# A change to a kernel

A Trainium2 kernel in Tile for eight cores. Each change is traced through the code before it is run; then its result is given, and at the end why.

## The inputs

From the reference program:

~~~python
kernel_name = 'mk_xattn_seq_d1_seqx_r4_5ea32c'
_drawn_inputs = setup_float32
def setup_float32(seed: int=0):
    np.random.seed(seed)
    _w = jnp.asarray
    def _rec_inputs():
        import jax
        import jax.numpy as jnp
        _rk = jax.random.key(0)
        x = -0.000125 + 0.9999 * jax.random.normal(jax.random.fold_in(_rk, 1), (32, 128, 1024), jnp.float32)
        _lenS = 128 - jax.random.randint(jax.random.fold_in(_rk, 7), (32,), 0, max(1, 128 // 4) + 1, jnp.int32)
        _lenS2 = 128 - jax.random.randint(jax.random.fold_in(_rk, 8), (32,), 0, max(1, 128 // 4) + 1, jnp.int32)
        _ctx_4096P = jax.random.normal(jax.random.fold_in(_rk, 11), (32, 16, 1024), jnp.float32)
        _ctx_4096c = jax.random.dirichlet(jax.random.fold_in(_rk, 511), 0.3 * jnp.ones((16,), jnp.float32), (32, 128))
        _ctx_4096t = jnp.einsum('bsk,bkd->bsd', _ctx_4096c, _ctx_4096P)
        _ctx_4096t = _ctx_4096t * jax.lax.rsqrt(jnp.mean(jnp.square(_ctx_4096t)) + 1e-12) * 0.953939
        ctx_4096 = -1.52775e-05 + 0.999936 * (_ctx_4096t + 0.3 * jax.random.normal(jax.random.fold_in(_rk, 611), (32, 128, 1024), jnp.float32))
        return (x, ctx_4096)
    x, ctx_4096 = _rec_inputs()
    def _L0_xattn_setup():
        import jax, jax.numpy as jnp
        import numpy as np
        NUM_HEADS = 8
        EPS = 1e-05
        def _conv1x1(W, b, t):
            return jnp.einsum('oc,bcl->bol', W, t) + b[None, :, None]
        key = jax.random.key(0)
        ks = jax.random.split(key, 12)
        B, C, E, L = (16, 128, 128, 1024)
        s = lambda k, shape, sc=1.0: jax.random.normal(k, shape, dtype=jnp.float32) * sc
        return {'x': s(ks[0], (B, E, L)), 'y': s(ks[1], (B, C, L)), 'Wq': s(ks[2], (E, C), 0.02), 'bq': jnp.zeros((E,), jnp.float32), 'Wk': s(ks[3], (E, C), 0.02), 'bk': jnp.zeros((E,), jnp.float32), 'Wv': s(ks[4], (E, E), 0.02), 'bv': jnp.zeros((E,), jnp.float32), 'Wo': s(ks[5], (E, E), 0.02), 'bo': jnp.zeros((E,), jnp.float32), 'gn_w': jnp.ones((E,), jnp.float32), 'gn_b': jnp.zeros((E,), jnp.float32)}
    _L0_xattn_all = _L0_xattn_setup()
    _L0_xattn_in = {k: v for k, v in _L0_xattn_all.items() if k in ('Wq', 'bq', 'Wk', 'bk', 'Wv', 'bv', 'Wo', 'bo', 'gn_w', 'gn_b')}
    del _L0_xattn_all
    return {'x': x, 'ctx_4096': ctx_4096, 'L0_xattn_Wq': _L0_xattn_in['Wq'], 'L0_xattn_bq': _L0_xattn_in['bq'], 'L0_xattn_Wk': _L0_xattn_in['Wk'], 'L0_xattn_bk': _L0_xattn_in['bk'], 'L0_xattn_Wv': _L0_xattn_in['Wv'], 'L0_xattn_bv': _L0_xattn_in['bv'], 'L0_xattn_Wo': _L0_xattn_in['Wo'], 'L0_xattn_bo': _L0_xattn_in['bo'], 'L0_xattn_gn_w': _L0_xattn_in['gn_w'], 'L0_xattn_gn_b': _L0_xattn_in['gn_b']}
def setup_float32(seed=0):
    import zlib
    import numpy as np
    out = dict(_drawn_inputs(seed))
    spreads = {'L0_xattn_bq': (0.0, 0.575),
     'L0_xattn_bk': (0.0, 0.575),
     'L0_xattn_bv': (0.0, 0.678),
     'L0_xattn_bo': (0.0, 0.1),
     'L0_xattn_gn_w': (1.0, 0.2),
     'L0_xattn_gn_b': (0.0, 0.1)}
    factors = {'ctx_4096': 4.089, 'L0_xattn_Wq': 2.903, 'L0_xattn_Wk': 2.724}
    for name, (base, spread) in spreads.items():
        noise = np.random.default_rng([zlib.crc32(name.encode()), seed]).standard_normal(out[name].shape)
        drawn = base * np.exp(spread * noise) if base else spread * noise
        out[name] = jnp.asarray(drawn.astype(out[name].dtype))
    for name, factor in factors.items():
        out[name] = (out[name] * factor).astype(out[name].dtype)
    return out
def setup_inputs():
    return {k: jnp.asarray(v).astype(jnp.bfloat16) for k, v in setup_float32(0).items()}
~~~

## The kernel

This version passes the check below.

~~~python
import ml_dtypes
import numpy as np
import concourse.bass as bass
import concourse.tile as tile
from concourse import mybir
from concourse.libnrt import PhysicalAddress
from concourse.replica_groups import logical_to_physical_core_id, get_dma_mask_from_physical
ALL = ("core_a", "core_b", "hbm")
FP = mybir.dt.float32
BF = mybir.dt.bfloat16
ALU = mybir.AluOpType
ACTF = mybir.ActivationFunctionType
ENG = mybir.EngineType
NB = 4
L = 1024
E = 128
EPS = 1e-5
ALLC, LO, HI = (0, L), (0, L // 2), (L // 2, L)
PIECES = [
    [[(0, LO)], [(0, HI)], [(1, LO)], [(1, HI)], [(4, LO), (4, HI), (2, LO), (2, HI)], [(5, ALLC), (6, ALLC)], [(3, ALLC)], [(7, ALLC)]],
    [[(0, ALLC)], [(1, ALLC)], [(4, ALLC), (2, ALLC)], [(5, ALLC), (6, ALLC)], [(3, ALLC)], [(7, ALLC)]],
    [[(0, ALLC)], [(1, ALLC), (4, ALLC), (2, ALLC)], [(5, ALLC), (6, ALLC)], [(3, ALLC)], [(7, ALLC)]],
    [[(0, ALLC)], [(1, ALLC), (4, ALLC), (2, ALLC)], [(5, ALLC), (6, ALLC), (3, ALLC)], [(7, ALLC)]],
]
DELAY = {6: 1, 5: 2, 3: 2, 7: 3}
def input_shard_spec():
    return {"x": (ALL, None, None), "ctx_4096": (ALL, None, None)}
def kernel(tc, ins, outs):
    nc = tc.nc
    x, y = ins["x"], ins["ctx_4096"]
    w = {k: ins["L0_xattn_" + k][:] for k in ("Wq", "bq", "Wk", "bk", "Wv", "bv", "Wo", "bo", "gn_w", "gn_b")}
    out = outs[0]
    PE, DVE, ACT = nc.tensor, nc.vector, nc.scalar
    head = np.arange(E) // 16
    table = np.where(head[:, None] == head[None, :], 0.0, -1e30)
    table = nc.inline_tensor(table.astype(ml_dtypes.bfloat16), name="head_mask")
    with (
        tc.sbuf_pool(name="const", bufs=1) as cp,
        tc.sbuf_pool(name="data", bufs=1) as dp,
        tc.sbuf_pool(name="work", bufs=2) as wp,
        tc.psum_pool(name="ps", bufs=1) as pp,
    ):
        land = {(r, j): dp.tile([E, L], BF, name=f"land{r}_{j}") for r in range(1, 8) for j in range(NB)}
        ob = [dp.tile([E, L], BF, name=f"ob{j}") for j in range(NB)]
        xs = [dp.tile([E, L], BF, name=f"x{j}") for j in range(NB)]
        ys = [[dp.tile([E, 512], BF, name=f"y{j}_{h}") for h in range(2)] for j in range(NB)]
        def load_y(eng, j, h):
            eng.dma_start(out=ys[j][h][:], in_=y[j][:, h * 512 : (h + 1) * 512])
        diff = cp.tile([E, E], mybir.dt.int32, name="diff")
        nc.gpsimd.iota(diff[:], pattern=[[1, E]], base=0, channel_multiplier=-1)
        ident = cp.tile([E, E], BF, name="ident")
        mask = cp.tile([E, E], BF, name="mask")
        wraw = {k: cp.tile([E, E], BF, name=k) for k in ("Wq", "Wk", "Wv", "Wo")}
        bqb = cp.tile([E, E], BF, name="bqb")
        bkb = cp.tile([E, E], BF, name="bkb")
        cols = cp.tile([E, 4], BF, name="cols")
        load_y(nc.sync, 0, 0)
        load_y(nc.sync, 0, 1)
        nc.sync.dma_start(out=wraw["Wk"][:], in_=w["Wk"])
        nc.sync.dma_start(out=xs[0][:], in_=x[0])
        nc.gpsimd.dma_start(out=bkb[:], in_=w["bk"].partition_broadcast(E))
        nc.gpsimd.dma_start(out=bqb[:], in_=w["bq"].partition_broadcast(E))
        for k in ("Wq", "Wo", "Wv"):
            nc.sync.dma_start(out=wraw[k][:], in_=w[k])
        nc.gpsimd.dma_start(out=mask[:], in_=table[:])
        for i, k in enumerate(("bv", "bo", "gn_w", "gn_b")):
            nc.gpsimd.dma_start(out=cols[:, i : i + 1], in_=w[k][:, None])
        bv, bo, gnw, gnb = (cols[:, i : i + 1] for i in range(4))
        ACT.preload_act_table_set("natural_log_exp_and_others")
        for j in range(1, NB):
            for h in range(2):
                load_y(nc.sync, j, h)
            nc.sync.dma_start(out=xs[j][:], in_=x[j])
        pid = nc.sync.partition_id()
        zero = nc.const_aps.tensor(0.0, [E, 1], FP).bitcast(BF)[:, 0:1]
        DVE.tensor_scalar(ident[:], diff[:], 0, None, ALU.is_equal)
        avg = cp.tile([E, E], FP, name="avg")
        DVE.memset(avg[:], 1.0 / (E * L))
        xT = [cp.tile([E, 8, 130], BF, name=f"xT{i}") for i in range(2)]
        yT = [cp.tile([E, 8, 130], BF, name=f"yT{i}") for i in range(2)]
        for t in yT + xT:
            DVE.memset(t[:, :, 128:130], 1.0)
        idle = cp.tile([E, 128], BF, name="idle")
        wqT = cp.tile([E, E], FP, name="wqT")
        wkT = cp.tile([E, E], FP, name="wkT")
        wvT = cp.tile([E, E], BF, name="wvT")
        woT = cp.tile([E, E], BF, name="woT")
        lbk = cp.tile([1, E], BF, name="lbk")
        gxs = [cp.tile([E, 130], BF, name=f"gxs{i}") for i in range(2)]
        gvs = [cp.tile([E, 130], BF, name=f"gvs{i}") for i in range(2)]
        B = [{} for _ in range(NB)]
        def wtr(k, o, tag, eng):
            tp = pp.tile([E, E], BF, tag=tag, name="tp")
            PE.transpose(tp[:], wraw[k][:], ident[:])
            ACT.copy(o[:], tp[:]) if eng is ACT else DVE.tensor_copy(o[:], tp[:])
        def tr(j, k, ts, tag):
            ps = B[j][k, ts] = pp.tile([E, len(ts), E], BF, tag=tag, bufs=2 if tag == "t" else 1, name=k + "p")
            for i, t in enumerate(ts):
                src = ys[j][t // 4][:, (t % 4) * 128 : (t % 4 + 1) * 128] if k == "y" else xs[j][:, t * 128 : (t + 1) * 128]
                PE.transpose(ps[:, i, :], src, ident[:])
        def trev(j, k, ts, on_act):
            o = (yT if k == "y" else xT)[j % 2][:, ts[0] : ts[-1] + 1, 0:128]
            i = B[j][k, ts][:]
            ACT.copy(o, i) if on_act else DVE.tensor_copy(o, i)
        def gram(j, k, ts=range(8)):
            if ts[0] == 0:
                B[j]["g" + k] = pp.tile([E, 130], FP, tag="g" + k, name="g" + k)
            s = (yT if k == "y" else xT)[j % 2]
            for t in ts:
                PE.matmul(B[j]["g" + k][:], s[:, t, 0:128], s[:, t, :], start=t == 0, stop=t == 7)
        def gyev(j):
            g = B[j]["gys"] = wp.tile([E, 130], FP, name="gys")
            DVE.tensor_copy(g[:], B[j]["gy"][:])
        def kt(j):
            t = B[j]["tp"] = pp.tile([E, E], FP, tag="gy", name="tkp")
            PE.matmul(t[:], B[j]["gys"][:, 0:128], wkT[:], start=True, stop=True)
        def bqs(j):
            b = B[j]["bs"] = wp.tile([E, E], FP, name="bs")
            ACT.activation(b[:], bqb[:], ACTF.Copy, scale=B[j]["gys"][:, 128:129])
        def ktev(j):
            t = B[j]["ts"] = wp.tile([E, E], FP, name="tks")
            DVE.scalar_tensor_tensor(t[:], bkb[:], B[j]["gys"][:, 128:129], B[j]["tp"][:], ALU.mult, ALU.add)
        def scores(j):
            sp = B[j]["sp"] = pp.tile([E, E], FP, tag="S", name="sp")
            PE.matmul(sp[:], bqb[0:1, :], lbk[:], start=True, stop=False)
            PE.matmul(sp[:], B[j]["bs"][:], wkT[:], start=False, stop=False)
            PE.matmul(sp[:], wqT[:], B[j]["ts"][:], start=False, stop=True)
        def rowmax(j):
            ms = B[j]["ms"] = wp.tile([E, E], FP, name="ms")
            nmax = B[j]["nmax"] = wp.tile([E, 1], FP, name="nmax")
            DVE.tensor_tensor_reduce(ms[:], B[j]["sp"][:], mask[:], -1.0 / float(E) ** 0.5, 3e38, ALU.add, ALU.min, nmax[:])
        def expo(j):
            ex = B[j]["ex"] = wp.tile([E, E], BF, name="ex")
            den = B[j]["den"] = wp.tile([E, 1], FP, name="den")
            ACT.activation(ex[:], B[j]["ms"][:], ACTF.Exp, bias=B[j]["nmax"][:], scale=-1.0, accum_out=den[:])
        def won_(j):
            won = B[j]["won"] = wp.tile([E, E], BF, name="won")
            rden = wp.tile([E, 1], FP, name="rden")
            DVE.reciprocal(rden[:], B[j]["den"][:])
            DVE.tensor_scalar(won[:], woT[:], rden[:], None, ALU.mult)
        def gxev(j):
            B[j]["gxs"] = gxs[j % 2]
            ACT.copy(gxs[j % 2][:, 0:129], B[j]["gx"][:, 0:129])
        def gdiag(j):
            gd = wp.tile([E, E], FP, name="gd")
            dg = B[j]["dg"] = wp.tile([E, 1], FP, name="dg")
            DVE.tensor_tensor_reduce(gd[:], B[j]["gx"][:, 0:128], ident[:], 1.0, EPS * L, ALU.mult, ALU.add, dg[:])
        def gxv(j):
            g = B[j]["gxv"] = pp.tile([E, E], FP, tag="gx", name="gxv")
            PE.matmul(g[:], B[j]["gxs"][:, 0:128], wvT[:], start=True, stop=True)
        def gxvev(j):
            g = B[j]["gxvs"] = wp.tile([E, E], BF, name="gxvs")
            ACT.copy(g[:], B[j]["gxv"][:])
        def gvv(j):
            g = B[j]["gvv"] = pp.tile([E, 130], FP, tag="gx", name="gvv")
            PE.matmul(g[:, 0:128], wvT[:], B[j]["gxvs"][:], start=True, stop=True, skip_group_check=True)
            PE.matmul(g[:, 128:129], wvT[:], B[j]["gxs"][:, 128:129], start=True, stop=True, skip_group_check=True)
        def gvvev(j):
            B[j]["gvs"] = gvs[j % 2]
            DVE.tensor_copy(gvs[j % 2][:, 0:129], B[j]["gvv"][:, 0:129])
        def vpre(j):
            vp = B[j]["vp"] = pp.tile([E, E], FP, tag="V", name="vp")
            for i in range(2):
                PE.matmul(vp[:], wvT[:], B[j]["gxs"][:, 0:128], start=i == 0, stop=False, skip_group_check=True)
            cs = B[j]["cs"] = pp.tile([E, 8], FP, tag="gx", name="cs")
            PE.matmul(cs[:, 0:2], ident[:], B[j]["gxs"][:, 128:130], start=True, stop=False, skip_group_check=True)
        def xcols(j, h):
            return xs[j][:].rearrange("p (q h c) -> h p q c", q=2, h=2)[h]
        def resid(j, hs=(0, 1)):
            B[j].setdefault("op", {})
            for h in hs:
                op = pp.tile([E, 2, 256], FP, tag=f"op{h}", name=f"op{h}")
                PE.matmul(op[:], ident[:], xcols(j, h), start=True, stop=False, skip_group_check=True)
                B[j]["op"][h] = op
        def p1(j):
            p = B[j]["p1"] = pp.tile([E, E], FP, tag="S", name="p1")
            PE.matmul(p[:], B[j]["ex"][:], B[j]["won"][:], start=True, stop=True)
        def p1ev(j):
            p1s = B[j]["p1s"] = wp.tile([E, E], BF, name="p1s")
            ACT.copy(p1s[:], B[j]["p1"][:])
        def stat(j):
            cs, gvs, p1s = B[j]["cs"], B[j]["gvs"], B[j]["p1s"]
            PE.matmul(cs[:, 0:2], p1s[:], gvs[:, 128:130], start=False, stop=True, skip_group_check=True)
            PE.matmul(B[j]["vp"][:], gvs[:, 0:128], p1s[:], start=False, stop=True, skip_group_check=True)
            m = B[j]["mp"] = pp.tile([E, E], FP, tag="S", name="mp")
            PE.matmul(m[:], wraw["Wv"][:], p1s[:], start=True, stop=True)
        def mev(j):
            mt = B[j]["mt"] = wp.tile([E, E], BF, name="mt")
            ACT.copy(mt[:], B[j]["mp"][:])
        def mx(j):
            for h in range(2):
                PE.matmul(B[j]["op"][h][:], B[j]["mt"][:], xcols(j, h), start=False, stop=True, skip_group_check=True)
        def sums(j):
            cs = B[j]["cs"]
            vm = wp.tile([E, E], FP, name="vm")
            st = B[j]["st"] = wp.tile([E, 2], FP, name="st")
            tt = B[j]["tt"] = wp.tile([E, 1], FP, name="tt")
            s1, cv = cs[:, 0:1], cs[:, 1:2]
            DVE.tensor_scalar(st[:, 0:1], cv, float(L), s1, ALU.mult, ALU.add)
            DVE.tensor_scalar(st[:, 1:2], st[:, 0:1], s1, cv, ALU.add, ALU.mult)
            DVE.tensor_tensor_reduce(vm[:], B[j]["vp"][:], B[j]["p1s"][:], 1.0, B[j]["dg"][:], ALU.mult, ALU.add, tt[:])
        def total1(j):
            PE.matmul(B[j]["cs"][:, 4:6], avg[:], B[j]["st"][:], start=True, stop=False, skip_group_check=True)
        def total2(j):
            PE.matmul(B[j]["cs"][:, 5:6], avg[:], B[j]["tt"][:], start=False, stop=True, skip_group_check=True)
        def affine1(j):
            mean, e2 = B[j]["cs"][:, 4:5], B[j]["cs"][:, 5:6]
            nv, ln, rstd, cmw = (wp.tile([E, 1], FP, name=n) for n in ("nv", "ln", "rstd", "cmw"))
            DVE.tensor_scalar(nv[:], mean, mean, e2, ALU.mult, ALU.subtract)
            DVE.scalar_tensor_tensor(cmw[:], B[j]["cs"][:, 1:2], mean, gnw, ALU.subtract, ALU.mult)
            ACT.activation(ln[:], nv[:], ACTF.Ln, scale=-1.0)
            ACT.activation(rstd[:], ln[:], ACTF.Exp, scale=-0.5)
            B[j]["rstd"], B[j]["cmw"] = rstd, cmw
        def affine2(j):
            sc, bi = (wp.tile([E, 1], FP, name=n) for n in ("sc", "bi"))
            DVE.tensor_tensor(sc[:], B[j]["rstd"][:], gnw, ALU.mult)
            DVE.scalar_tensor_tensor(bi[:], B[j]["cmw"][:], B[j]["rstd"][:], gnb, ALU.mult, ALU.add)
            B[j]["sc"], B[j]["bi"] = sc, bi
        def apply(j, parts=1):
            op, sc, bi = B[j]["op"], B[j]["sc"], B[j]["bi"]
            o = ob[j][:].rearrange("p (q h c) -> h p q c", q=2, h=2)
            n = 2 // parts
            for i in range(0, 2, n):
                ACT.activation(o[0][:, i : i + n], op[0][:, i : i + n], ACTF.Identity, bias=bi[:], scale=sc[:])
                DVE.tensor_scalar(o[1][:, i : i + n], op[1][:, i : i + n], sc[:], bi[:], ALU.mult, ALU.add)
        groups = [list(range(8))]
        with tc.collective(
            replica_groups=groups, shared_outs=[t[:] for t in land.values()], sems=sum(g[0][0] > 0 for p in PIECES for g in p)
        ) as cc:
            sems = iter(cc.sems)
            sem = {}
            for j, p in enumerate(PIECES):
                for g in p:
                    if g[0][0]:
                        sg = next(sems)
                        sem.update({(r, j, c): sg for r, c in g})
            def send(j):
                for arm in tc.SwitchCoreId([ENG.Pool]):
                    rank = arm.logical % 8
                    root = logical_to_physical_core_id(arm.logical - rank, arm.node_id_4)
                    pa = PhysicalAddress.from_phys(root, node_id=arm.node_id_4)
                    def count(r):
                        src = logical_to_physical_core_id(arm.logical + r, arm.node_id_4)
                        return get_dma_mask_from_physical(src, root).bit_count()
                    if rank == 0:
                        if j == 0:
                            cc.wait_entry_barrier(synchronizes=[t[:] for t in land.values()])
                        for g in PIECES[j]:
                            if g[0][0]:
                                cc.wait_inc(
                                    sem[g[0][0], j, g[0][1]],
                                    sum(count(r) for r, _ in g),
                                    acquire=[land[r, j][:, a:b] for r, (a, b) in g],
                                )
                    for _ in range(DELAY.get(rank, 0)):
                        nc.gpsimd.tensor_copy(idle[:], ob[j][:, 704:832])
                    for r, (a, b) in (p for g in PIECES[j] for p in g):
                        if rank and r == rank:
                            cc.remote_dma(
                                land[rank, j][:, a:b],
                                ob[j][:, a:b],
                                remote_sem=sem[rank, j, (a, b)],
                                pid=pa.pnc,
                                routing_id=pa.rid,
                                dma_engine_mask=get_dma_mask_from_physical(int(arm) % 128, root),
                            )
            with tc.manual_schedule(engines={ENG.PE, ENG.DVE, ENG.Activation, ENG.Pool}):
                wm = pp.tile([E, 512], FP, tag="S", name="wm")
                def warm(n, cols):
                    for _ in range(n):
                        PE.matmul(wm[:, 0:cols], zero.to_broadcast([E, E]), zero.to_broadcast([E, cols]), start=True, stop=True)
                A, Z = (0, 1, 2, 3), (4, 5, 6, 7)
                Q = [(0, 1), (2, 3), (4, 5), (6, 7)]
                warm(20, 128)
                for i, tag in enumerate(("t", "V", "t", "gx")):
                    tr(0, "y", Q[i], tag)
                    trev(0, "y", Q[i], i % 2 == 1)
                for q in Q:
                    gram(0, "y", q)
                wtr("Wk", wkT, "op0", ACT)
                tr(0, "x", A, "t")
                gyev(0)
                bqs(0)
                kt(0)
                wtr("Wq", wqT, "op1", ACT)
                tr(0, "x", Z, "t")
                trev(0, "x", A, True)
                DVE.tensor_scalar(lbk[:], bkb[0:1, :], float(L), None, ALU.mult)
                ktev(0)
                trev(0, "x", Z, False)
                scores(0)
                wtr("Wo", woT, "op0", ACT)
                wtr("Wv", wvT, "op1", ACT)
                rowmax(0)
                gram(0, "x")
                tr(1, "y", A, "t")
                expo(0)
                for i in range(2):
                    DVE.tensor_copy(gxs[i][:, 129:130], bo)
                    DVE.tensor_copy(gvs[i][:, 129:130], bv)
                gxev(0)
                gdiag(0)
                won_(0)
                gxv(0)
                p1(0)
                gxvev(0)
                trev(1, "y", A, False)
                tr(1, "y", Z, "t")
                for j in range(NB):
                    n = j + 1 if j + 1 < NB else None
                    if j:
                        p1(j)
                    p1ev(j)
                    gvv(j)
                    gvvev(j)
                    vpre(j)
                    resid(j)
                    stat(j)
                    mev(j)
                    sums(j)
                    total1(j)
                    if n:
                        trev(n, "y", Z, True)
                        gram(n, "y")
                    total2(j)
                    if n:
                        gyev(n)
                        bqs(n)
                    affine1(j)
                    mx(j)
                    if n:
                        kt(n)
                        tr(n, "x", A, "t")
                        tr(n, "x", Z, "t")
                    affine2(j)
                    apply(j, 1 if j else 2)
                    if n:
                        ktev(n)
                        scores(n)
                        trev(n, "x", A, True)
                        rowmax(n)
                        trev(n, "x", Z, False)
                        expo(n)
                        gram(n, "x")
                        gxev(n)
                        won_(n)
                        gdiag(n)
                        gxv(n)
                        gxvev(n)
                        if n + 1 < NB:
                            tr(n + 1, "y", A, "t")
                            tr(n + 1, "y", Z, "t")
                            trev(n + 1, "y", A, False)
                    send(j)
        with tc.If(pid == 0):
            for j, p in enumerate(PIECES):
                for r, (a, b) in (q for g in p for q in g):
                    if r in (2, 4) and (a, b) == LO:
                        continue
                    if r in (2, 4):
                        a, b = ALLC
                    src = land[r, j] if r else ob[j]
                    nc.sync.dma_start(out=out[r * NB + j][:, a:b], in_=src[:, a:b])
~~~

## The check

Each version is built for the chip and then run in the instruction-level simulator with its race detector on. The run must end, and the outputs must be finite and agree with the reference within bounds. A version can fail by a data race, a semaphore race, a deadlock, NaN or inf, wrong values, a read of memory that it has not written, or a refusal by the build. The simulator fills memory that was never written with NaN and refuses most reads of bytes that still belong to an earlier tile. Tile gives a tile its slot at its first write; tiles of one tag take their slots in the order in which the code first writes them, while other ready work may be reordered; a deadlock over slots is found when the kernel is built.

## Change 1, to the kernel above

~~~diff
--- before.py
+++ after.py
@@ -86,6 +86,9 @@
         wvT = cp.tile([E, E], BF, name="wvT")
         woT = cp.tile([E, E], BF, name="woT")
         lbk = cp.tile([1, E], BF, name="lbk")
+        tt = [cp.tile([E, 2], FP, name=f"tt{i}") for i in range(2)]
+        for t in tt:
+            DVE.memset(t[:], 0.0)
         gxs = [cp.tile([E, 130], BF, name=f"gxs{i}") for i in range(2)]
         gvs = [cp.tile([E, 130], BF, name=f"gvs{i}") for i in range(2)]
         B = [{} for _ in range(NB)]
@@ -104,13 +107,13 @@
             ACT.copy(o, i) if on_act else DVE.tensor_copy(o, i)
         def gram(j, k, ts=range(8)):
             if ts[0] == 0:
-                B[j]["g" + k] = pp.tile([E, 130], FP, tag="g" + k, name="g" + k)
+                B[j]["g" + k] = pp.tile([E, 400], FP, tag="g" + k, name="g" + k)
             s = (yT if k == "y" else xT)[j % 2]
             for t in ts:
-                PE.matmul(B[j]["g" + k][:], s[:, t, 0:128], s[:, t, :], start=t == 0, stop=t == 7)
+                PE.matmul(B[j]["g" + k][:, 0:130], s[:, t, 0:128], s[:, t, :], start=t == 0, stop=t == 7)
         def gyev(j):
             g = B[j]["gys"] = wp.tile([E, 130], FP, name="gys")
-            DVE.tensor_copy(g[:], B[j]["gy"][:])
+            DVE.tensor_copy(g[:], B[j]["gy"][:, 0:130])
         def kt(j):
             t = B[j]["tp"] = pp.tile([E, E], FP, tag="gy", name="tkp")
             PE.matmul(t[:], B[j]["gys"][:, 0:128], wkT[:], start=True, stop=True)
@@ -120,11 +123,12 @@
         def ktev(j):
             t = B[j]["ts"] = wp.tile([E, E], FP, name="tks")
             DVE.scalar_tensor_tensor(t[:], bkb[:], B[j]["gys"][:, 128:129], B[j]["tp"][:], ALU.mult, ALU.add)
-        def scores(j):
+        def scores1(j):
             sp = B[j]["sp"] = pp.tile([E, E], FP, tag="S", name="sp")
             PE.matmul(sp[:], bqb[0:1, :], lbk[:], start=True, stop=False)
             PE.matmul(sp[:], B[j]["bs"][:], wkT[:], start=False, stop=False)
-            PE.matmul(sp[:], wqT[:], B[j]["ts"][:], start=False, stop=True)
+        def scores2(j):
+            PE.matmul(B[j]["sp"][:], wqT[:], B[j]["ts"][:], start=False, stop=True)
         def rowmax(j):
             ms = B[j]["ms"] = wp.tile([E, E], FP, name="ms")
             nmax = B[j]["nmax"] = wp.tile([E, 1], FP, name="nmax")
@@ -138,32 +142,31 @@
             rden = wp.tile([E, 1], FP, name="rden")
             DVE.reciprocal(rden[:], B[j]["den"][:])
             DVE.tensor_scalar(won[:], woT[:], rden[:], None, ALU.mult)
-        def gxev(j):
+        def gxev(j, on_act=True):
             B[j]["gxs"] = gxs[j % 2]
-            ACT.copy(gxs[j % 2][:, 0:129], B[j]["gx"][:, 0:129])
+            o, i = gxs[j % 2][:, 0:129], B[j]["gx"][:, 0:129]
+            ACT.copy(o, i) if on_act else DVE.tensor_copy(o, i)
         def gdiag(j):
             gd = wp.tile([E, E], FP, name="gd")
             dg = B[j]["dg"] = wp.tile([E, 1], FP, name="dg")
             DVE.tensor_tensor_reduce(gd[:], B[j]["gx"][:, 0:128], ident[:], 1.0, EPS * L, ALU.mult, ALU.add, dg[:])
         def gxv(j):
-            g = B[j]["gxv"] = pp.tile([E, E], FP, tag="gx", name="gxv")
-            PE.matmul(g[:], B[j]["gxs"][:, 0:128], wvT[:], start=True, stop=True)
+            g = B[j]["gx"][:, 136:264]
+            PE.matmul(g, B[j]["gxs"][:, 0:128], wvT[:], start=True, stop=True, skip_group_check=True)
         def gxvev(j):
             g = B[j]["gxvs"] = wp.tile([E, E], BF, name="gxvs")
-            ACT.copy(g[:], B[j]["gxv"][:])
+            ACT.copy(g[:], B[j]["gx"][:, 136:264])
         def gvv(j):
-            g = B[j]["gvv"] = pp.tile([E, 130], FP, tag="gx", name="gvv")
+            g = B[j]["gx"][:, 264:394]
             PE.matmul(g[:, 0:128], wvT[:], B[j]["gxvs"][:], start=True, stop=True, skip_group_check=True)
             PE.matmul(g[:, 128:129], wvT[:], B[j]["gxs"][:, 128:129], start=True, stop=True, skip_group_check=True)
         def gvvev(j):
             B[j]["gvs"] = gvs[j % 2]
-            DVE.tensor_copy(gvs[j % 2][:, 0:129], B[j]["gvv"][:, 0:129])
+            DVE.tensor_copy(gvs[j % 2][:, 0:129], B[j]["gx"][:, 264:393])
         def vpre(j):
             vp = B[j]["vp"] = pp.tile([E, E], FP, tag="V", name="vp")
             for i in range(2):
                 PE.matmul(vp[:], wvT[:], B[j]["gxs"][:, 0:128], start=i == 0, stop=False, skip_group_check=True)
-            cs = B[j]["cs"] = pp.tile([E, 8], FP, tag="gx", name="cs")
-            PE.matmul(cs[:, 0:2], ident[:], B[j]["gxs"][:, 128:130], start=True, stop=False, skip_group_check=True)
         def xcols(j, h):
             return xs[j][:].rearrange("p (q h c) -> h p q c", q=2, h=2)[h]
         def resid(j, hs=(0, 1)):
@@ -179,32 +182,33 @@
             p1s = B[j]["p1s"] = wp.tile([E, E], BF, name="p1s")
             ACT.copy(p1s[:], B[j]["p1"][:])
         def stat(j):
-            cs, gvs, p1s = B[j]["cs"], B[j]["gvs"], B[j]["p1s"]
-            PE.matmul(cs[:, 0:2], p1s[:], gvs[:, 128:130], start=False, stop=True, skip_group_check=True)
-            PE.matmul(B[j]["vp"][:], gvs[:, 0:128], p1s[:], start=False, stop=True, skip_group_check=True)
-            m = B[j]["mp"] = pp.tile([E, E], FP, tag="S", name="mp")
-            PE.matmul(m[:], wraw["Wv"][:], p1s[:], start=True, stop=True)
+            g, p1s = B[j]["gvs"], B[j]["p1s"]
+            m = B[j]["mp"] = pp.tile([E, 144], FP, tag="S", name="mp")
+            B[j]["cs"], B[j]["tot"] = m[:, 136:138], m[:, 140:142]
+            PE.matmul(B[j]["cs"], ident[:], B[j]["gxs"][:, 128:130], start=True, stop=False, skip_group_check=True)
+            PE.matmul(B[j]["cs"], p1s[:], g[:, 128:130], start=False, stop=True, skip_group_check=True)
+            PE.matmul(B[j]["vp"][:], g[:, 0:128], p1s[:], start=False, stop=True, skip_group_check=True)
+            PE.matmul(m[:, 0:128], wraw["Wv"][:], p1s[:], start=True, stop=True, skip_group_check=True)
         def mev(j):
             mt = B[j]["mt"] = wp.tile([E, E], BF, name="mt")
-            ACT.copy(mt[:], B[j]["mp"][:])
+            ACT.copy(mt[:], B[j]["mp"][:, 0:128])
         def mx(j):
             for h in range(2):
                 PE.matmul(B[j]["op"][h][:], B[j]["mt"][:], xcols(j, h), start=False, stop=True, skip_group_check=True)
         def sums(j):
-            cs = B[j]["cs"]
+            s1, cv = B[j]["cs"][:, 0:1], B[j]["cs"][:, 1:2]
             vm = wp.tile([E, E], FP, name="vm")
             st = B[j]["st"] = wp.tile([E, 2], FP, name="st")
-            tt = B[j]["tt"] = wp.tile([E, 1], FP, name="tt")
-            s1, cv = cs[:, 0:1], cs[:, 1:2]
             DVE.tensor_scalar(st[:, 0:1], cv, float(L), s1, ALU.mult, ALU.add)
+            DVE.tensor_tensor_reduce(
+                vm[:], B[j]["vp"][:], B[j]["p1s"][:], 1.0, B[j]["dg"][:], ALU.mult, ALU.add, tt[j % 2][:, 1:2]
+            )
             DVE.tensor_scalar(st[:, 1:2], st[:, 0:1], s1, cv, ALU.add, ALU.mult)
-            DVE.tensor_tensor_reduce(vm[:], B[j]["vp"][:], B[j]["p1s"][:], 1.0, B[j]["dg"][:], ALU.mult, ALU.add, tt[:])
-        def total1(j):
-            PE.matmul(B[j]["cs"][:, 4:6], avg[:], B[j]["st"][:], start=True, stop=False, skip_group_check=True)
-        def total2(j):
-            PE.matmul(B[j]["cs"][:, 5:6], avg[:], B[j]["tt"][:], start=False, stop=True, skip_group_check=True)
+        def total(j):
+            PE.matmul(B[j]["tot"], avg[:], tt[j % 2][:], start=True, stop=False, skip_group_check=True)
+            PE.matmul(B[j]["tot"], avg[:], B[j]["st"][:], start=False, stop=True, skip_group_check=True)
         def affine1(j):
-            mean, e2 = B[j]["cs"][:, 4:5], B[j]["cs"][:, 5:6]
+            mean, e2 = B[j]["tot"][:, 0:1], B[j]["tot"][:, 1:2]
             nv, ln, rstd, cmw = (wp.tile([E, 1], FP, name=n) for n in ("nv", "ln", "rstd", "cmw"))
             DVE.tensor_scalar(nv[:], mean, mean, e2, ALU.mult, ALU.subtract)
             DVE.scalar_tensor_tensor(cmw[:], B[j]["cs"][:, 1:2], mean, gnw, ALU.subtract, ALU.mult)
@@ -278,75 +282,84 @@
                 for q in Q:
                     gram(0, "y", q)
                 wtr("Wk", wkT, "op0", ACT)
-                tr(0, "x", A, "t")
+                tr(0, "x", Q[0], "t")
+                wtr("Wq", wqT, "op1", ACT)
                 gyev(0)
+                DVE.tensor_scalar(lbk[:], bkb[0:1, :], float(L), None, ALU.mult)
                 bqs(0)
                 kt(0)
-                wtr("Wq", wqT, "op1", ACT)
+                trev(0, "x", Q[0], False)
+                scores1(0)
+                tr(0, "x", Q[1], "t")
                 tr(0, "x", Z, "t")
-                trev(0, "x", A, True)
-                DVE.tensor_scalar(lbk[:], bkb[0:1, :], float(L), None, ALU.mult)
                 ktev(0)
-                trev(0, "x", Z, False)
-                scores(0)
-                wtr("Wo", woT, "op0", ACT)
+                trev(0, "x", Q[1], True)
+                trev(0, "x", Z, True)
+                scores2(0)
+                wtr("Wo", woT, "op0", DVE)
                 wtr("Wv", wvT, "op1", ACT)
                 rowmax(0)
                 gram(0, "x")
                 tr(1, "y", A, "t")
+                tr(1, "y", Z, "t")
+                resid(0)
+                for i in range(2):
+                    nc.gpsimd.tensor_copy(gxs[i][:, 129:130], bo)
+                    nc.gpsimd.tensor_copy(gvs[i][:, 129:130], bv)
+                gxev(0, False)
                 expo(0)
-                for i in range(2):
-                    DVE.tensor_copy(gxs[i][:, 129:130], bo)
-                    DVE.tensor_copy(gvs[i][:, 129:130], bv)
-                gxev(0)
+                gxv(0)
+                gxvev(0)
+                won_(0)
+                p1(0)
                 gdiag(0)
-                won_(0)
-                gxv(0)
-                p1(0)
-                gxvev(0)
+                gvv(0)
+                p1ev(0)
+                gvvev(0)
+                vpre(0)
                 trev(1, "y", A, False)
-                tr(1, "y", Z, "t")
                 for j in range(NB):
                     n = j + 1 if j + 1 < NB else None
                     if j:
                         p1(j)
-                    p1ev(j)
-                    gvv(j)
-                    gvvev(j)
-                    vpre(j)
-                    resid(j)
+                        p1ev(j)
+                    if n:
+                        trev(n, "y", Z, True)
+                        tr(n, "x", A, "t")
                     stat(j)
+                    if n:
+                        trev(n, "x", A, True)
+                        tr(n, "x", Z, "t")
+                        gram(n, "y")
+                    sums(j)
                     mev(j)
-                    sums(j)
-                    total1(j)
-                    if n:
-                        trev(n, "y", Z, True)
-                        gram(n, "y")
-                    total2(j)
+                    total(j)
                     if n:
                         gyev(n)
                         bqs(n)
+                    mx(j)
                     affine1(j)
-                    mx(j)
                     if n:
                         kt(n)
-                        tr(n, "x", A, "t")
-                        tr(n, "x", Z, "t")
+                        trev(n, "x", Z, False)
+                        gram(n, "x")
                     affine2(j)
                     apply(j, 1 if j else 2)
                     if n:
+                        scores1(n)
                         ktev(n)
-                        scores(n)
-                        trev(n, "x", A, True)
+                        scores2(n)
+                        gxev(n)
+                        gxv(n)
                         rowmax(n)
-                        trev(n, "x", Z, False)
+                        gxvev(n)
                         expo(n)
-                        gram(n, "x")
-                        gxev(n)
+                        gvv(n)
+                        gvvev(n)
                         won_(n)
                         gdiag(n)
-                        gxv(n)
-                        gxvev(n)
+                        vpre(n)
+                        resid(n)
                         if n + 1 < NB:
                             tr(n + 1, "y", A, "t")
                             tr(n + 1, "y", Z, "t")
~~~

### Trace

1. The diff in its order.
   - `tt`: two `[E, 2]` fp32 SBUF tiles, zeroed by DVE.
   - `gram`: the tile grows to 400 fp32, tags `gx` and `gy`; slices 0:130.
   - `scores` is split into `scores1` and `scores2`, tag `S`.
   - `gxev` may run on DVE.
   - `gxv` and `gvv` become slices 136:264 and 264:394 of the gram tile.
   - `cs` leaves tag `gx` for columns 136:138 of `mp` (tag `S`, now 144 wide); totals go to 140:142.
   - `sums`/`total`: `tt` column 1 replaces the `[E, 1]` tile, and the matmul order is swapped.
   - Prologue: `x` 0 is split into Q[0], Q[1], Z; `bo`/`bv` copies move to Pool; `resid(0)`, `gvv(0)`, `p1ev(0)`, `vpre(0)` move before the loop.
   - Loop body: transposes, grams, `vpre(n)`, `resid(n)` are moved.

2. Bank sizes. The tags are `t` with 2 slots and `gy`, `gx`, `S`, `V`, `op0`, `op1` with one each: 8 banks. 400 × 4 = 1600 bytes and 144 × 4 = 576 bytes, both under 2 KiB. `gvv` ends at column 394 and `gvvev` reads 264:393, of which 264:392 and 392 are written by its two matmuls. The unwritten column 393 is not read. SBUF grows by a few bytes.

3. Does a `start=True` of `gxv` or `gvv` spoil the gram values in the same bank? The Trainium skill's PSUM page says that such a matmul clears bits over the bank, not data. The gram group has ended at `t == 7`, and `gxv` is a single matmul. No later matmul accumulates into 0:130 or 136:264, so `gdiag`, reading 0:128 after `gxv`, still finds the gram. Closed.

4. Do different engines touch this bank at once? For j=0 the traced order is DVE `gxev`, PE `gxv`, ACT `gxvev`, DVE `gdiag`, PE `gvv`, DVE `gvvev`. All are accesses of one tile, and Tile serializes any same-bank pair of two engines within a tensor, reads included. The order is acyclic: `gvv` waits for `gxvev` and `gdiag`; `gdiag` sits on DVE behind `won_(0)`, which needs `expo(0)` on ACT, which needs `rowmax(0)`. On PE, `gxv` and `p1` stand before `gvv`, and neither needs `gdiag`. For n=1 the order is ACT `gxev`, PE `gxv`, ACT `gxvev`, PE `gvv`, DVE `gvvev`, DVE `gdiag`; that runs forward too.

5. The `mp` bank in `stat`. `cs` is started with `ident[:]` and then accumulated with `p1s`, with no start in that bank between. Then `m[:, 0:128]` starts and clears bits, but `cs` is already complete. Could `total` lose a part? It starts 140:142 with `tt`, and the next matmul in the bank adds `st`, with nothing between. Bits for `cs` are then clear, but `affine1` only reads its data on DVE.

6. Value of the total. The old form was column 0 = avg·st0 and column 1 = avg·(st1 + tt). The new one is avg·[0, tt] + avg·[st0, st1], the same. Column 0 of `tt` comes from `DVE.memset(t[:], 0.0)`; `sums` writes only `1:2`. The local assignment of `tt` is gone from `sums`, so the name reaches the outer list. At j=2 `tt[0]` is rewritten after `total(0)`, a tracked dependency. `stat` names its local `g`, so `gvs` stays the outer list in `gvvev`.

7. Slot order of `S`: `wm`, `sp`(0), `p1`(0), `mp`(0), `sp`(1), `p1`(1), and so on. `p1`(0) waits for `rowmax(0)`; `mp`(0) waits for `p1ev(0)`, before the loop on ACT; `sp`(1) in `scores1(1)` waits for `sums`, `mev` and the last reader, `affine1(0)` on DVE. Is any of those behind PE work that follows `scores1(1)`? `affine1(0)` needs `total(0)`, earlier on PE; before it on DVE stands `gyev(1)`, needing `gram(1, "y")`, earlier too. Closed.

8. Slots of `t` in the prologue: y Q0, y Q2, x Q0, x Q1, x Z, y1 A, y1 Z. x Z needs x Q0 evacuated by DVE `trev(0, "x", Q[0], False)`; before it on DVE are `gyev` and `lbk`, with their PE work earlier. y1 A needs x Q1 and y1 Z needs x Z, both on ACT before the `Wv` copy. In the loop at j=0, x1 A needs y1 A out, on DVE before the loop, and x1 Z needs y1 Z out, the first ACT item. y2 A and y2 Z need x1 A (ACT) and x1 Z (DVE, before `affine2(0)`). At j=1 the same pattern repeats, with y2 A evacuated at the end of j=0. At j=3 nothing is transposed.

9. `gx` and `gy`. `gram(1, "x")` needs all readers of the tile of j=0 finished: `gxev`, `gxvev`, `gdiag`, `gvvev`, all before the loop. `gram(2, "x")` needs `gvvev(1)` and `gdiag(1)`, issued in the tail of j=0. `gram(n, "y")` needs `tkp` read by `ktev` of the previous batch; `kt(n)` needs `gyev(n)`, which waits on that gram. Closed.

10. `V` and `op`. `vpre(0)` takes `V` after y Q1 of batch 0 left it; `vpre(1)` comes after `sums(0)` read `vp`. `stat` adds to `vp` with no other start in that bank. `resid(0)` needs the `Wo` and `Wv` copies, on DVE and ACT before; `resid(1)` needs `apply(0)`, which waits on `mx(0)` and `affine2(0)`, earlier. For j=3 both come from the tail of j=2.

11. Moved reads in SBUF. `gxs[:, 128:130]` in `stat` has column 128 from `gxev` and 129 from Pool; `gvs` likewise. `cols` is loaded by DMA before, so Pool waits on it; these are SBUF operands, legal for Pool, and precede every `send`. `xT`/`yT` columns 128:130 are set once; `trev` writes 0:128 only. x0's three pieces cover t = 0 to 7. `gxs[0]` and `gvs[0]` for n=2 are rewritten in the tail of j=1, after `stat(0)`. `dg(1)`, written in the tail of j=0, is read by `sums(1)` from its own of two buffers.

12. Engine legality. The `tensor_scalar` calls in `sums` and `affine1` have one PSUM tensor and pointer scalars, which the Trainium skill does not count as tensor inputs. `tensor_tensor_reduce` reads `vp` from PSUM and `p1s` from SBUF. The sends, their semaphores and the land tiles are untouched.

13. Weighing: no fault is found. The riskiest new access is `gdiag(0)` on DVE beside `gxv` and `gvv` writing the same bank; Tile's same-bank serialization inside one tile closes it, and the skill's clearing of bits but not data keeps the gram. The forecast is a pass, with residual risk in slot order.

Verdict before the run: it passes the check (chance of passing: 88 in 100).

### Result

The version passed the check.

## Why change 1 passed

A near version deadlocked:

~~~text
concourse.bass_interp.DeadlockException: Deadlock detected!
Tile gxv_435 (needed by I-436, InstMatmult from kernel.py::155) is waiting for a slot of tag 'gx' of pool 'ps' (bufs=1); all of that tag's slots are held by gx_411.
If the tiles on a line above must be live at the same time, raise bufs= for their tag or give some of them another tag.
Core 0, ins I-441, InstTensorCopy from kernel.py::158 deadlocked waiting for instruction I-436, InstMatmult from kernel.py::155 to complete in instruction I-441
Core 0, ins I-444, InstActivation from kernel.py::139 deadlocked waiting for instruction I-441, InstTensorCopy from kernel.py::158 to start in instruction I-444
[cut]
~~~

From that version to this one:

~~~diff
--- before.py
+++ after.py
@@ -108,11 +108,11 @@
         def gram(j, k, ts=range(8)):
             if ts[0] == 0:
-                B[j]["g" + k] = pp.tile([E, 130], FP, tag="g" + k, name="g" + k)
+                B[j]["g" + k] = pp.tile([E, 400], FP, tag="g" + k, name="g" + k)
             s = (yT if k == "y" else xT)[j % 2]
             for t in ts:
-                PE.matmul(B[j]["g" + k][:], s[:, t, 0:128], s[:, t, :], start=t == 0, stop=t == 7)
+                PE.matmul(B[j]["g" + k][:, 0:130], s[:, t, 0:128], s[:, t, :], start=t == 0, stop=t == 7)
         def gyev(j):
             g = B[j]["gys"] = wp.tile([E, 130], FP, name="gys")
-            DVE.tensor_copy(g[:], B[j]["gy"][:])
+            DVE.tensor_copy(g[:], B[j]["gy"][:, 0:130])
         def kt(j):
             t = B[j]["tp"] = pp.tile([E, E], FP, tag="gy", name="tkp")
@@ -152,16 +152,16 @@
             DVE.tensor_tensor_reduce(gd[:], B[j]["gx"][:, 0:128], ident[:], 1.0, EPS * L, ALU.mult, ALU.add, dg[:])
         def gxv(j):
-            g = B[j]["gxv"] = pp.tile([E, E], FP, tag="gx", name="gxv")
-            PE.matmul(g[:], B[j]["gxs"][:, 0:128], wvT[:], start=True, stop=True)
+            g = B[j]["gx"][:, 136:264]
+            PE.matmul(g, B[j]["gxs"][:, 0:128], wvT[:], start=True, stop=True, skip_group_check=True)
         def gxvev(j):
             g = B[j]["gxvs"] = wp.tile([E, E], BF, name="gxvs")
-            ACT.copy(g[:], B[j]["gxv"][:])
+            ACT.copy(g[:], B[j]["gx"][:, 136:264])
         def gvv(j):
-            g = B[j]["gvv"] = pp.tile([E, 130], FP, tag="gx", name="gvv")
+            g = B[j]["gx"][:, 264:394]
             PE.matmul(g[:, 0:128], wvT[:], B[j]["gxvs"][:], start=True, stop=True, skip_group_check=True)
             PE.matmul(g[:, 128:129], wvT[:], B[j]["gxs"][:, 128:129], start=True, stop=True, skip_group_check=True)
         def gvvev(j):
             B[j]["gvs"] = gvs[j % 2]
-            DVE.tensor_copy(gvs[j % 2][:, 0:129], B[j]["gvv"][:, 0:129])
+            DVE.tensor_copy(gvs[j % 2][:, 0:129], B[j]["gx"][:, 264:393])
         def vpre(j):
             vp = B[j]["vp"] = pp.tile([E, E], FP, tag="V", name="vp")
~~~

The riskiest place is the late `gdiag`. In each loop tail it now comes after `gxv`, `gxvev`, `expo`, `gvv`, `gvvev` and `won_`, yet it still reads the gram `B[j]["gx"][:, 0:128]`. What keeps this right is `g = B[j]["gx"][:, 136:264]` and `264:394`: the results sit in spare columns of the 400-wide gram tile, so no new slot of the single-slot tag `gx` is needed.

The near version kept `pp.tile([E, E], FP, tag="gx", name="gxv")`, and its message says `gxv_435` waits for the slot held by `gx_411`. That slot is freed only after every reader of the gram, `gdiag` included. `gdiag` waits on DVE behind `won_`, which needs `expo`; `expo` (likely I-444) waits on ACT behind `gxvev` (likely I-441); and `gxvev` needs `gxv` (I-436). That is a cycle. `gvvev` before `gdiag` on DVE closes a second one. This order is the loop tail's, likely n=1.

In the kernel before the change, `gdiag(n)` came before `gxv(n)`.

Sharing the bank is sound: the Trainium skill's PSUM page says a start clears bits over the bank, not data, and the gram is complete by then. The rule on slots comes from the message and the code.

On a chip. No chip run of this version is shown, and a pass in the simulator leaves that open.

The trace in hindsight. The forecast was right. Step 4 decided it: it ran the bank's accesses for j=0 and for n=1 through PE, ACT and DVE, with `gdiag` last in the tail, and found them acyclic; step 3 showed that the gram survives the later starts. Step 9 correctly held the slot of `gx` until `gxev`, `gxvev`, `gdiag` and `gvvev` are done. No conclusion in the trace is false, but two details are. Step 12 says that the `tensor_scalar` calls each have one PSUM tensor, while the second one in `sums` reads `st` from SBUF and takes only its pointer scalars from PSUM. Step 6 gives the local name in `stat` as the reason why `gvvev` sees the outer `gvs`, but a local of one function cannot change a name in another. The pass settles the slot order of `t`, `S`, `gx`, `V` and the `op` tags, which step 13 left as residual risk. Nothing rested on left-out lines.

To carry over. When a late read of a PSUM tile is moved behind work that needs a new tile of the same single-slot tag, follow each engine's order from the new tile's first write back to that read; writing into spare columns of the live tile avoids the slot wait, if the earlier accumulation in that bank is complete.
